# A change to a kernel

A Trainium2 kernel in raw Bass. Each change is traced through the code before it is run; then its result is given, and at the end why.

## The inputs

From the reference program:

~~~python
kernel_name = 'mk_gnn_resnorm_d4_gnn_r32_032b86'
~~~

The reference program's inputs, by name, type and shape:

~~~text
x: float32 [3125, 32]
src: int32 [100000]
dst: int32 [100000]
edge_attr_3: float32 [100000, 3]
edge_attr_32: float32 [100000, 32]
edge_attr_4: float32 [100000, 4]
edge_attr_5: float32 [100000, 5]
edge_weight: float32 [100000]
edge_weight1: float32 [100000, 1]
L1_gnn_W: float32 [6, 8, 8]
L2_gnn_W1: float32 [32, 64]
L2_gnn_b1: float32 [64]
L2_gnn_W2: float32 [64, 256]
L2_gnn_b2: float32 [256]
L2_gnn_si_w0: float32 [8, 8]
L2_gnn_si_w1: float32 [8, 8]
L3_gnn_Wq: float32 [32, 32]
L3_gnn_Wk: float32 [32, 32]
L3_gnn_Wv: float32 [32, 32]
L3_gnn_Wo: float32 [32, 32]
~~~

## The kernel

This version passes the check below. Parts that the changes do not touch are left out, as marked.

~~~python
from contextlib import ExitStack
import math
import numpy as np
import concourse.bass as bass
from concourse import mybir
F32 = mybir.dt.float32
I32 = mybir.dt.int32
BF16 = mybir.dt.bfloat16
ALU = mybir.AluOpType
ACT = mybir.ActivationFunctionType
AX = mybir.AxisListType
N, E, D = 3125, 100000, 32
P = 125
TE = E // P
T = 20
B = 2 * T
ITERS = TE // B
L = 128
H = -(-N // L)
# ... lines 20 to 22 left out
M = 8
HEADS, DH = 4, 8
HID = 64
GW = 15 * M
KV = 2 * D
# ... lines 28 to 33 stand in the diff
    def __init__(self, eng, sem):
        self.eng, self.sem, self.count, self.loop = eng, sem, 0, None
    def step(self, inst):
        inst.then_inc(self.sem, 1)
        self.count += 1
    def settle(self):
        if self.loop:
            i, per, first, _ = self.loop
            self.eng.wait_ge(self.sem, (i - first) * per + self.count)
        else:
            self.eng.wait_ge(self.sem, self.count)
    def enter(self, i, per, first=0):
        self.loop = (i, per, first, self.count)
    def leave(self, iters):
        _, per, _, base = self.loop
        assert self.count - base == per, (self.count - base, per)
        self.count, self.loop = base + iters * per, None
def gnn_kernel(nc, x, src, dst, ea3, ea32, ea4, ea5, ew, ew1, w_tp, w_mlp1, b_mlp1, w_mlp2,
               b_mlp2, si0, si1, wq, wk, wv, wo, out):
    ctx = ExitStack()
    with ctx:
        def sb(name, shape, dt=F32):
            return ctx.enter_context(nc.sbuf_tensor(name, shape, dt))
        def sem(name):
            return ctx.enter_context(nc.semaphore(name))
        def dram(name, shape, dt=F32):
            return nc.dram_tensor(name, shape, dt).ap()
        node_g = dram("node_g", (NPAD, GW))
        node_x = dram("node_x", (NPAD, D))
        node_kv = dram("node_kv", (NPAD, KV))
        node_q = dram("node_q", (NPAD, D))
# ... lines 65 to 70 stand in the diff
        wide = big[:, 0:T * 4 * M * M].rearrange("p (t i c) -> p t i c", t=T, i=M)
        at += T * 4 * M * M
# ... lines 73 to 85 left out
        hid = big[:, at:at + 2 * (T // 4) * P].rearrange("p (r n) -> p r n", r=2)
        at += 2 * (T // 4) * P
# ... lines 88 to 94 stand in the diff
        xg = sb("xg", [128, B * GW])
        rows0 = xg[:, 0:B * D].rearrange("p (t c) -> p t c", c=D)
        rows1 = xg[:, :].rearrange("p (t c) -> p t c", c=GW)
        rows3 = xg[:, 0:B * KV].rearrange("p (t c) -> p t c", c=KV)
        nodeout = xg[:, 0:H * GW].rearrange("p (h c) -> p h c", h=H)
        kvout = xg[:, 0:H * KV].rearrange("p (h c) -> p h c", h=H)
# ... lines 101 to 112 stand in the diff
        tmp = work[:, B * D:B * D + T * 24].rearrange("p (t c) -> p t c", c=24)
        tmp2 = work[:, B * D + T * 24:B * D + 2 * T * 24].rearrange("p (t c) -> p t c", c=24)
        shx = work[:, B * D + 2 * T * 24:B * D + 2 * T * 24 + 4 * T].rearrange("p (t c) -> p t c", c=4)
        qs = work[:, 0:B * D].rearrange("p (t c) -> p t c", c=D)
        qe = work[:, B * D:2 * B * D].rearrange("p (t c) -> p t c", c=D)
        sc_flat = sb("sc", [128, HEADS * TE])
# ... lines 119 to 134 stand in the diff
        end_c = sb("end_c", [128, H])
        start_c = sb("start_c", [128, H])
        end_i = sb("end_i", [128, H], I32)
        start_i = sb("start_i", [128, H], I32)
# ... lines 139 to 146 stand in the diff
        stretch = sb("stretch", [128, 1])
        brow = sb("brow", [H, L])
# ... lines 149 to 155 stand in the diff
        wmix = sb("wmix", [D, GW])
        w1blk = sb("w1blk", [128, 2, 128])
# ... lines 158 to 173 stand in the diff
        s_prev = sem("before_loaded")
        s_prev0 = sem("before_cleared")
        s_x = sem("x_loaded")
# ... lines 177 to 180 left out
        s_b2 = sem("b2_rows_split")
        s_b2m = sem("b2_rows_moved")
        s_const = sem("pool_constants_done")
        s_iota = sem("pool_iota_done")
        s_idx = [[sem(f"idx_loaded_{l}_{s}") for s in range(2)] for l in range(4)]
        s_gat = [[sem(f"rows_gathered_{l}_{s}") for s in range(2)] for l in range(4)]
        s_use = [[sem(f"rows_used_{l}_{s}") for s in range(2)] for l in range(4)]
        s_val = [sem(f"values_kept_{s}") for s in range(2)]
# ... lines 189 to 194 left out
        s_onehot = sem("onehots_ready")
        s_hist = sem("histogram_ready")
        s_zero = sem("zero_ready")
        s_qz = sem("qstart_cleared")
        v_done = sem("vector_done")
# ... lines 200 to 211 left out
        s_xn = sem("x_ready")
# ... lines 213 to 228 left out
        s_wu = sem("edge_weights_used")
# ... lines 230 to 235 stand in the diff
        SWID = [D, D, D, RW]
        ZERO_DMAS = TE * D // 800
        WBANKS = [0, 1, 2, 7]
        TQ = T // 4
# ... lines 240 to 245 stand in the diff
                wlist.append((wmix[M + j:M + j + 22:3, (first + n) * M:(first + n + 1) * M], w_tp[c, :, :]))
# ... lines 247 to 264 left out
        def _(sp):
            dst2 = dst.rearrange("(p t) -> p t", p=P)
            src2 = src.rearrange("(p t) -> p t", p=P)
            sums_v = sums.rearrange("(p t) c -> p t c", p=P)
            sums3_v = sums3.rearrange("(p t) c -> p t c", p=P)
            ef_v = ea32.rearrange("(p t) c -> p (t c)", p=P)
# ... lines 271 to 276 stand in the diff
            sp.dma_start(before[0:P, 1:2], dst2[:, 0:1], allow_slow_non_contiguous=True).then_inc(s_prev, 16)
            def node_rows(l):
                if l == 1:
                    sp.wait_ge(s_pc, NG)
                    sp.dma_start(node_g.rearrange("(h l) c -> l h c", l=L), nodeout).then_inc(s_nw, 16)
                elif l == 2:
                    sp.wait_ge(s_xn, 2)
                    sp.dma_start(node_x.rearrange("(h l) c -> l h c", l=L), xn[:, :, :]).then_inc(s_nw, 16)
                else:
                    sp.wait_ge(s_pc, 3 * NG)
                    sp.dma_start(node_kv.rearrange("(h l) c -> l h c", l=L), kvout).then_inc(s_nw, 16)
                    sp.dma_start(node_q.rearrange("(h l) c -> l h c", l=L), qout).then_inc(s_nw, 16)
# ... lines 289 to 302 stand in the diff
                            sp.dma_start(ef[0:P, s, :], ef_v[:, bass.ds((i * B + s * T) * D, T * D)]).then_inc(s_ef[s], 16)
                        if l == 3 and s == 0:
                            if not isinstance(i, int):
                                sp.wait_ge(s_qu, i)
                            sp.dma_start(qs[0:P, :, :].rearrange("p t c -> p (t c)"),
                                         qs_v[:, bass.ds(i * (B * D), B * D)]).then_inc(s_ql, 16)
# ... lines 309 to 328 left out
            with sp.Fori(0, TE // EB // 2) as i:
                for s in range(2):
                    sp.wait_ge(s_acc3[s], i + 1)
                    sp.dma_start(sums3_v[:, bass.ds((i * 2 + s) * EB, EB), :], accs[s][0:P, :, :]).then_inc(s_sum3[s], 16)
            sp.wait_ge(s_xn, 4)
            sp.dma_start(out[0:L * HF, :].rearrange("(h l) c -> l h c", l=L), xn[:, 0:HF, :]).then_inc(s_out, 16)
            sp.dma_start(out[L * HF:N, :], xn[0:REST, HF, :]).then_inc(s_out, 16)
            sp.wait_ge(s_out, 32)
        @block.gpsimd
        def _(pool):
# ... lines 339 to 347 stand in the diff
                               base=-127, pattern=[[0, 128]], channel_multiplier=1).then_inc(s_const, 1)
            for l in range(4):
                for s in range(2):
                    pool.sem_inc(s_use[l][s], 1)
            for s in range(2):
                pool.sem_inc(s_val[s], 1)
            tables = [x, node_g, node_x, node_kv]
            slots = [rows0, rows1, rows0, rows3]
            for l in range(4):
# ... lines 357 to 366 left out
                with pool.Fori(0, ITERS) as i:
                    for s in range(2):
                        pool.wait_ge(s_idx[l][s], i * 16 + 16)
                        pool.wait_ge(s_use[l][s], i + 1)
# ... lines 371 to 377 stand in the diff
                if l == 0:
                    pool.wait_ge(s_gidx, 1)
                if l < 3:
                    pool.wait_ge(s_sum, (l + 1) * ITERS * 16)
                else:
                    for s in range(2):
                        pool.wait_ge(s_sum3[s], TE // EB // 2 * 16)
# ... lines 385 to 389 left out
        def _(vec):
# ... lines 391 to 405 left out
            ch.step(vec.tensor_copy(iota_l[:, :], iota_i[:, :]))
# ... lines 407 to 414 stand in the diff
                                                   carry[0:P, f:f + 1], ALU.mult, ALU.add))
                ch.settle()
# ... lines 417 to 428 stand in the diff
                    ch.step(vec.tensor_copy(hilof[0:P, :, :], hilo[0:P, :, :]))
                    ch.settle()
                    ch.step(vec.tensor_tensor(hi_eq[0:P, :, :], iota_l[0:P, 0:H].unsqueeze(1).broadcast_to([P, T, H]),
                                              rep(hilof[0:P, 0, :], [P, T, H]), ALU.is_equal))
# ... lines 433 to 450 stand in the diff
            ch.step(vec.tensor_copy(tot[:, :], bank[0][:, 64:64 + H]))
# ... lines 452 to 455 left out
            vec.tensor_tensor(end_c[:, 1:H], hist[:, 1:H], cum[:, 0:H - 1], ALU.add).then_inc(s_hidx, 1)
# ... lines 457 to 469 left out
            ch.step(vec.scalar_tensor_tensor(spill[0:P, :], xg[0:P, 0:NPAD], edge_end[0:P, 0:1], spill[0:P, :],
# ... lines 471 to 477 stand in the diff
                ch.step(vec.tensor_scalar(wmix[:, M:8 * M], wmix[:, M:8 * M], 1 / math.sqrt(3), None, ALU.mult))
# ... lines 479 to 504 left out
            def layernorm(l):
# ... lines 506 to 516 left out
                vec.tensor_scalar(stat[:, 1, :], stat[:, 1, :], 1 / D, EPS, ALU.mult, ALU.add).then_inc(s_var, 1)
# ... lines 518 to 520 left out
                vec.tensor_tensor(xn[:, :, :], centred, rep(stat[:, 1, :], [L, H, D]), ALU.mult).then_inc(s_xn, 1)
# ... lines 522 to 527 stand in the diff
            a, d = math.sqrt(0.1), math.sqrt(1 / 30)
# ... lines 529 to 532 left out
            for jk in (0, 8):
                ch.step(vec.scalar_tensor_tensor(quad[0:P, :, jk], sh5[0:P, :, 2], -d, quad[0:P, :, jk], ALU.mult, ALU.add))
# ... lines 535 to 542 stand in the diff
                    r, m = rows1[0:P, here, :], msg[0:P, here, :]
                    sh = sh3[0:P, bass.ds(col, T), :]
                    ta, tb = tmp[0:P, :, :], tmp2[0:P, :, :]
                    ch.settle()
# ... lines 547 to 552 stand in the diff
                                              rep(sh, [P, T, 3, M]), ALU.mult))
                    ch.settle()
                    ch.step(vec.tensor_reduce(dots[0:P, :, :], ta.rearrange("p t (k o) -> p t o k", k=3), AX.X, ALU.add))
# ... lines 556 to 561 stand in the diff
                    ch.step(vec.tensor_tensor(m[:, :, M:D], m[:, :, M:D], ta, ALU.add))
                    ch.settle()
                    ch.step(vec.tensor_tensor(m[:, :, M:D], m[:, :, M:D], tb, ALU.subtract))
                    for j in range(3):
# ... lines 566 to 571 left out
                        else:
                            vec.tensor_tensor(by3(t_), g5, q3, ALU.mult).then_inc(s_use[1][s], 1)
                            vec.wait_ge(s_use[1][s], i + 2)
# ... lines 575 to 581 stand in the diff
                                          xn[:, :, M:D].rearrange("p h (o k) -> p h k o", k=3),
                                          rows[:, :, M:D].rearrange("p h (k o) -> p h k o", k=3), ALU.add))
            rows = summed(1)
            add_swapped(rows)
# ... lines 586 to 593 stand in the diff
                    r, m, w, pr, rd = rows0[0:P, here, :], msg[0:P, here, :], wide[0:P], prod[0:P], red[0:P, :, :]
# ... lines 595 to 614 left out
                    vec.wait_ge(s_wu, i * 2 + s + 2)
# ... lines 616 to 620 left out
                    ch.step(vec.tensor_tensor(m[:, :, 0:M], m[:, :, 0:M], rd[:, :, 2 * M:3 * M], ALU.add))
# ... lines 622 to 641 stand in the diff
                                                   qcarry[0:P, f:f + 1], ALU.mult, ALU.add))
                ch.settle()
                vec.tensor_copy(qcarry[0:P, :], qe[0:P, B - 1, :]).then_inc(s_qu, 1)
                vec.wait_ge(s_qu, i + 1)
# ... lines 646 to 658 stand in the diff
                for h in range(HEADS):
# ... lines 660 to 663 left out
            for s in range(2):
                vec.wait_ge(s_val[s], ITERS + 1)
# ... lines 666 to 736 left out
        def _(pe):
            def spilled(l):
                w, cols = SWID[l], SCOL[l]
                if l < 3:
                    pe.wait_ge(s_acc, (l + 1) * ITERS)
                    state = carry[0:P, 0:D]
                else:
                    pe.wait_ge(s_acc3[1], TE // EB // 2)
                    state = accs[1][0:P, EB - 1, :]
                for h in range(H):
                    n, c = (0, h) if h < cols else (1, h - cols)
# ... lines 748 to 753 stand in the diff
                    if g < NG:
                        if g >= 2:
                            pe.wait_ge(s_tc, call * NG + g - 1)
                        for k in range(min(4, H - 4 * g)):
                            last = pe.transpose(bank[3 + g % 2][0:D, k * L:(k + 1) * L], rows[:, 4 * g + k, :], ident[:, :])
                        last.then_inc(s_tp, 1)
                    if g:
# ... lines 761 to 764 left out
                        for k in range(min(4, H - 4 * j)):
                            h = 4 * j + k
                            last = pe.matmul(bank[5 + j % 2][:, k * w:(k + 1) * w], xT[0:D, h * L:(h + 1) * L], weights,
# ... lines 768 to 779 stand in the diff
            pe.transpose(bank[0][0:H, 128:256], end_c[:, :], ident[:, :]).then_inc(s_tback, 1)
            pe.wait_ge(s_bld, 48)
            pe.transpose(bank[0][:, 256:256 + H], brow[:, :], ident[0:H, 0:H]).then_inc(s_tback, 1)
            pe.wait_ge(s_gidx, 1)
            spilled(0)
# ... lines 785 to 790 stand in the diff
            pe.wait_ge(s_b2m, 48)
            pe.wait_ge(s_tc, 2 * NG)
            pe.wait_ge(s_pc, 2 * NG)
            with pe.Fori(0, ITERS) as i:
                for s in range(2):
                    pe.wait_ge(s_ef[s], i * 16 + 16)
                    for g in range(TQ):
                        place = bank[3][:, g * P:(g + 1) * P] if g < 4 else bank[4][:, 0:P]
                        last = pe.transpose(place, ef[0:P, s, g * 4 * D:(g + 1) * 4 * D], ident[0:P, 0:P])
# ... lines 800 to 803 left out
                    for r in range(2):
                        last = pe.matmul(bank[4][:, (1 + r) * 128:(1 + r) * 128 + P], w1blk[:, r, :], efT[:, 4 * P:5 * P],
# ... lines 806 to 808 left out
                    for j in range(PAIRS):
# ... lines 810 to 812 left out
                        for r in range(2):
                            o = bank[WBANKS[(s * PAIRS + j) % 4]][0:P, r * 256:(r + 1) * 256]
                            pe.matmul(o, ones3[:, 0:P], b2rows[:, :], start=True, stop=False)
                            last = pe.matmul(o, hid[q * HID:(q + 1) * HID, r, g * P:(g + 1) * P],
                                             w2[q * HID:(q + 1) * HID, :], start=False, stop=True)
                        last.then_inc(s_wp, 1)
            pe.wait_ge(s_wc, ITERS * 2 * PAIRS)
# ... lines 820 to 825 stand in the diff
            last.then_inc(s_tback, 1)
            pe.wait_ge(s_tail, 4)
            pe.transpose(bank[0][0:P, 0:HEADS], fT[:, 4, 0:P], ident[0:HEADS, 0:HEADS])
            pe.transpose(bank[0][0:P, HEADS:2 * HEADS], fT[:, 6, 0:P], ident[0:HEADS, 0:HEADS]).then_inc(s_tback, 1)
# ... lines 830 to 833 left out
        def _(act):
            act.dma_start(ew1_s[0:P, :], ew1.rearrange("(p t) c -> p (t c)", p=P)).then_inc(s_attr, 16)
# ... lines 836 to 841 stand in the diff
            for place, weights in wlist:
                act.dma_start(place, weights, allow_slow_non_contiguous=True).then_inc(s_wts, 16)
            act.wait_ge(s_zero, 1)
# ... lines 845 to 853 stand in the diff
            def evacuate(call):
                w = PROJ[call]
                for g in range(NG + 1):
                    if g < NG:
                        n = min(4, H - 4 * g)
                        act.wait_ge(s_tp, call * NG + g + 1)
                        act.copy(xT[0:D, 4 * g * L:(4 * g + n) * L], bank[3 + g % 2][0:D, 0:n * L]).then_inc(s_tc, 1)
                    if g:
                        j = g - 1
                        n = min(4, H - 4 * j)
                        hs = slice(4 * j, 4 * j + n)
                        got = bank[5 + j % 2][:, 0:n * w].rearrange("p (h c) -> p h c", c=w)
                        act.wait_ge(s_pj, call * NG + j + 1)
                        if call == 0:
                            act.copy(nodeout[:, hs, :], got).then_inc(s_pc, 1)
                        elif call == 2:
                            act.copy(kvout[:, hs, :], got[:, :, 0:KV])
# ... lines 871 to 878 stand in the diff
            with act.Fori(0, ITERS) as i:
                for s in range(2):
                    act.wait_ge(s_eft[s], i + 1)
                    act.copy(efT[:, 0:4 * P], bank[3][:, 0:4 * P]).then_inc(s_efc, 1)
                    act.copy(efT[:, 4 * P:5 * P], bank[4][:, 0:P]).then_inc(s_efc, 1)
# ... lines 884 to 889 left out
                    act.wait_ge(s_wu, i * 2 + s + 1)
                    for j in range(PAIRS):
                        act.wait_ge(s_wp, i * (2 * PAIRS) + s * PAIRS + j + 1)
                        t = 4 * (j // 2) + j % 2
                        act.copy(wide[0:P, t:t + 3:2, :, :].rearrange("p t i c -> p t (i c)"),
# ... lines 895 to 904 stand in the diff
            root(3)
# ... lines 906 to 923 left out
~~~

## The check

Each version is built for the chip and then run in the instruction-level simulator with its race detector on. The run must end, and the outputs must be finite and agree with the reference within bounds. A version can fail by a data race, a semaphore race, a deadlock, NaN or inf, wrong values, a read of memory that it has not written, or a refusal by the build. The simulator fills memory that was never written with NaN and refuses most reads of bytes that still belong to an earlier tile.

## Change 1, to the kernel above

~~~diff
--- before.py
+++ after.py
@@ -28,6 +28,12 @@
 RW = D + HEADS
 EB = 50
 EPS = 1e-5
+A, C, S = 7, 4, 3
+Q = 4
+LOOK = [2, 1, 0, 2]
+LOOKED = [2 * ITERS * sum(LOOK[:l]) for l in range(5)]
+GATHERED = [T - Q * g for g in LOOK]
+F16 = mybir.dt.float16
 BIG = 1e30
 DUMP = E
 class Chain:
@@ -65,6 +71,7 @@
         qstart = dram("qstart", (E + NPAD, D))
         sums = dram("sums", (E, D))
         sums3 = dram("sums3", (E, RW))
+        rcrow = dram("rcrow", (2, E), F16)
         bounds = dram("bounds", (1, NPAD + 1))
         big = sb("big", [128, 25600])
         at = 0
@@ -88,7 +95,14 @@
         sh5_flat = big[:, at:at + TE * 5]
         sh5 = sh5_flat.rearrange("p (t c) -> p t c", c=5)
         at += TE * 5
+        zero = big[:, at:at + 800]
+        at += 800
         assert at <= 25600
+        lo_le = big[:, 0:T * L // 2].bitcast(BF16).rearrange("p (t c) -> p t c", c=L)
+        hi_eq = big[:, 1280:1280 + T * H // 2].bitcast(BF16).rearrange("p (t c) -> p t c", c=H)
+        src_f = big[:, 2000:2000 + 3 * TE].rearrange("p (a t) -> p a t", a=3)
+        src_i = big[:, 4400:4400 + TE].bitcast(I32)
+        turned = big[:, 5200:5200 + 8 * P].bitcast(F16).rearrange("p (b a e) -> p b a e", b=8, a=2)
         quad = big[:, 0:9 * TE].rearrange("p (t c) -> p t c", c=9)
         xT = big[:, 0:NPAD]
         vals = big[:, :].rearrange("p (t c) -> p t c", c=D)
@@ -101,12 +115,14 @@
         qout = xg[:, H * KV:H * (KV + D)].rearrange("p (h c) -> p h c", h=H)
         centred = xg[:, 3000:3000 + H * D].rearrange("p (h c) -> p h c", h=H)
         squares = xg[:, 3800:3800 + H * D].rearrange("p (h c) -> p h c", h=H)
+        ends = xg[:, 0:H * RW]
+        si_s = xg[:, 1280:1280 + H * D].rearrange("p (h c) -> p h c", h=H)
         fwd = xg[:, 0:HEADS * TE].rearrange("p (h t) -> p h t", h=HEADS)
         acc2 = sb("acc2", [128, 2 * EB * RW])
         acc = acc2[:, 0:B * D].rearrange("p (t c) -> p t c", c=D)
         accs = [acc2[:, s * EB * RW:(s + 1) * EB * RW].rearrange("p (t c) -> p t c", c=RW) for s in range(2)]
-        lo_le = acc2[:, 1280:2560].bitcast(BF16).rearrange("p (t c) -> p t c", c=L)
-        hi_eq = acc2[:, 2560:2560 + T * H // 2].bitcast(BF16).rearrange("p (t c) -> p t c", c=H)
+        onehot = acc2[:, 1280:1280 + A * 250].bitcast(BF16).rearrange("p (a e) -> p a e", a=A)
+        masked = acc2[:, 3040:3540]
         bwd = acc2[:, 0:HEADS * TE].rearrange("p (h t) -> p h t", h=HEADS)
         work = sb("work", [128, 2 * B * D])
         msg = work[:, 0:B * D].rearrange("p (t c) -> p t c", c=D)
@@ -119,16 +135,25 @@
         sc = sc_flat[:, :].rearrange("p (h t) -> p h t", h=HEADS)
         sh3_flat = sc_flat[:, 0:TE * 3]
         sh3 = sh3_flat.rearrange("p (t c) -> p t c", c=3)
+        table = sb("table", [128, A, Q * P], F16)
+        parts = sb("parts", [128, A, S, C * D], BF16)
+        rc_f = sb("rc", [128, 2 * 2 * Q * P])
+        rc = [rc_f[:, s_ * 1000:(s_ + 1) * 1000].bitcast(F16).rearrange("p (a e) -> p a e", a=2) for s_ in range(2)]
+        red = rc_f[:, 0:T * 48].rearrange("p (t c) -> p t c", c=48)
+        stack_i = sb("stack_i", [128, D])
+        stack_mix = sb("stack_mix", [128, GW])
+        stack_kv = sb("stack_kv", [128, KV])
+        stacks = [stack_i, stack_mix, None, stack_kv]
+        pnum = sb("pnum", [128, 1 + A], I32)
+        cval = sb("cval", [128, 3])
         spill = sb("spill", [128, NPAD])
         keep = sb("keep", [128, TE])
         neg = sb("neg", [128, TE + 1])
         dst_i = neg[:, 0:TE].bitcast(I32)
         idx = [sb(f"idx{s}", [128, T], I32) for s in range(2)]
         carry = sb("carry", [128, RW])
-        qfirst = sb("qfirst", [128, D])
         before = sb("before", [128, 8], I32)
         beforef = sb("beforef", [128, 4])
-        ends = sb("ends", [128, H * RW])
         xn = sb("xn", [128, H, D])
         stat = sb("stat", [128, 2, H])
         has = sb("has", [128, H])
@@ -139,8 +164,6 @@
         tot = sb("tot", [128, H])
         hist = sb("hist", [128, H])
         cum = sb("cum", [128, H])
-        si_s = sb("si_s", [128, H, D])
-        red = sb("red", [128, T, 48])
         dots = sb("dots", [128, T, M])
         inits = sb("inits", [128, 2 * HEADS])
         packed = sb("packed", [128, 4, HEADS])
@@ -149,7 +172,7 @@
         hilo = sb("hilo", [128, 2, T], I32)
         hilof = sb("hilof", [128, 2, T])
         iota_l = sb("iota_l", [128, L])
-        iota_i = sb("iota_i", [128, L], I32)
+        iota_i = big[:, 6200:6200 + L].bitcast(I32)
         edge_end = sb("edge_end", [128, 2])
         ident = sb("ident", [128, 128])
         last_l = sb("last_l", [128, 128])
@@ -158,16 +181,15 @@
         w2 = sb("w2", [128, 4 * M * M])
         w2v = w2[:, :].rearrange("p (i c) -> p i c", i=M)
         b1 = sb("b1", [128, 1])
-        b2f = sb("b2f", [1, 4 * M * M])
+        b2f = sc_flat[0:1, 2784:2784 + 4 * M * M]
         b2fv = b2f[:, :].rearrange("p (i c) -> p i c", i=M)
-        b2p = sb("b2p", [1, 3, 4 * M * M], BF16)
+        b2p = sc_flat[0:1, 2400:2400 + 3 * 2 * M * M].bitcast(BF16).rearrange("p (k n) -> p k n", k=3)
         b2rows = sb("b2rows", [3, 4 * M * M], BF16)
         ones3 = sb("ones3", [3, 128], BF16)
         wsi = sb("wsi", [D, D])
         wkvq = sb("wkvq", [D, 3 * D])
         wos = sb("wos", [D, D])
-        zero = sb("zero", [128, 800])
-        fT = sb("fT", [HEADS, 7, 128])
+        fT = work[0:HEADS, 0:7 * 128].rearrange("h (a p) -> h a p", a=7)
         qcarry = sb("qcarry", [128, D])
         bank = [ctx.enter_context(nc.psum_tensor(f"bank{i}", [128, 512], F32)) for i in range(8)]
         s_dst = sem("dst_loaded")
@@ -230,6 +252,19 @@
         s_exp = sem("exponentials_ready")
         s_max = sem("maxima_subtracted")
         s_out = sem("out_written")
+        s_src = sem("src_loaded")
+        s_rcf = sem("src_split")
+        s_rct = sem("src_split_turned")
+        s_rcc = sem("src_turned_copied")
+        s_rcw = sem("rcrow_written")
+        s_rc = [sem(f"rc_loaded_{s}") for s in range(2)]
+        s_stk = sem("stacks_loaded")
+        s_parts = sem("parts_ready")
+        s_oh = sem("onehot_halves_ready")
+        s_lk = sem("candidates_summed")
+        s_mk = sem("candidates_masked")
+        s_lp = sem("rows_turned")
+        s_lc = sem("looked_up_rows_copied")
         NG = -(-H // 4)
         PROJ = [GW, D, 3 * D, D]
         SCOL = [16, 16, 16, 14]
@@ -240,6 +275,7 @@
         PAIRS = T // 2
         def rep(ap, dims):
             return ap.unsqueeze(len(ap.shape)).broadcast_to(dims)
+        RC0 = [0, 16 * ITERS, 0, 2 * 16 * ITERS]
         wlist = [(wmix[0:M, 0:M], w_tp[0, :, :]), (wmix[0:M, 7 * M:8 * M], w_tp[2, :, :])]
         for c, first, comps in ((1, 1, (0, 1, 2)), (3, 4, (0, 1, 2)), (4, 8, (1, 2, 0, 1)), (5, 12, (0, 1, 2))):
             for n, j in enumerate(comps):
@@ -271,6 +307,7 @@
             qs_v = qstart[0:E, :].rearrange("(p t) c -> p (t c)", p=P)
             bounds_hl = [bounds[0:1, k:k + NPAD].rearrange("a (h l) -> (a h) l", l=L) for k in range(2)]
             sp.dma_start(dst_i[0:P, :], dst2).then_inc(s_dst, 16)
+            sp.dma_start(src_i[0:P, :], src2).then_inc(s_src, 16)
             sp.dma_start(ew_s[0:P, :], ew.rearrange("(p t) -> p t", p=P)).then_inc(s_ew, 16)
             sp.wait_ge(s_prev0, 1)
             sp.dma_start(before[1:P, 0:1], dst2[0:P - 1, TE - 1:TE], allow_slow_non_contiguous=True).then_inc(s_prev, 16)
@@ -289,14 +326,38 @@
             for l in range(4):
                 if l:
                     for s in range(2):
-                        sp.wait_ge(s_gat[l - 1][s], ITERS * 16 * T)
+                        sp.wait_ge(s_gat[l - 1][s], ITERS * 16 * GATHERED[l - 1])
                 if l == 3:
                     sp.wait_ge(s_qw, 16 * H)
+                if l == 0:
+                    def rc_out():
+                        for b in range(8):
+                            for a in range(2):
+                                sp.dma_start(rcrow[a:a + 1, b * 100 * P:(b + 1) * 100 * P].rearrange("a (t e) -> (a t) e", e=P),
+                                             turned[0:100, b, a, :]).then_inc(s_rcw, 16)
+                        sp.wait_ge(s_rcw, 256)
+                if l == 3:
+                    sp.wait_ge(s_mk, LOOKED[3])
+                if l == 3:
+                    sp.wait_ge(s_wu, 2 * ITERS + 1)
+                def rc_in(i, s):
+                    n = Q * LOOK[l] * P
+                    if not isinstance(i, int):
+                        sp.wait_ge(s_mk, i * (2 * LOOK[l]) + (LOOKED[l] + (s - 1) * LOOK[l]))
+                    sp.dma_start(rc[s][:, :, 0:n],
+                                 rcrow[:, bass.ds((i * B + s * T + GATHERED[l]) * P, n)].partition_broadcast(128)).then_inc(s_rc[s], 16)
                 def loads(i):
                     for s in range(2):
                         if not isinstance(i, int):
-                            sp.wait_ge(s_gat[l][s], i * (16 * T))
+                            sp.wait_ge(s_gat[l][s], i * (16 * GATHERED[l]))
                         sp.dma_start(idx[s][0:P, :], src2[:, bass.ds(i * B + s * T, T)]).then_inc(s_idx[l][s], 16)
+                        if l == 0 and s == 1 and isinstance(i, int):
+                            sp.wait_ge(s_rcc, 16)
+                            rc_out()
+                            for k in range(2):
+                                rc_in(0, k)
+                        elif LOOK[l] and (l or not isinstance(i, int)):
+                            rc_in(i, s)
                         if l == 2:
                             if not isinstance(i, int):
                                 sp.wait_ge(s_eft[s], i)
@@ -339,9 +400,11 @@
             pool.iota(iota_i[:, :], [[1, L]], base=0, channel_multiplier=0).then_inc(s_iota, 1)
             pool.iota(before[:, 2:3], [[0, 1]], base=TE, channel_multiplier=TE).then_inc(s_iota, 1)
             pool.iota(start_i[:, :], [[L, H]], base=DUMP, channel_multiplier=1).then_inc(s_iota, 1)
+            pool.iota(pnum[:, 0:1], [[0, 1]], base=0, channel_multiplier=1).then_inc(s_iota, 1)
+            pool.iota(pnum[:, 1:1 + A], [[L, A]], base=0, channel_multiplier=1).then_inc(s_iota, 1)
             pool.memset(ident[:, :], 0.0).then_inc(s_iota, 1)
             pool.memset(last_l[:, :], 0.0).then_inc(s_iota, 1)
-            pool.wait_ge(s_iota, 5)
+            pool.wait_ge(s_iota, 7)
             pool.affine_select(out=ident[:, :], in_=ident[:, :], compare_op=ALU.not_equal, fill=1.0,
                                base=0, pattern=[[-1, 128]], channel_multiplier=1).then_inc(s_const, 1)
             pool.affine_select(out=last_l[:, :], in_=last_l[:, :], compare_op=ALU.not_equal, fill=1.0,
@@ -371,7 +434,7 @@
                         if l == 3:
                             pool.wait_ge(s_val[s], i + 1)
                         pool.sem_inc(s_begun, 1)
-                        for t in range(T):
+                        for t in range(GATHERED[l]):
                             pool.indirect_dma_start(slots[l][0:P, s * T + t, :], None, tables[l],
                                                     bass.IndirectOffsetOnAxis(ap=idx[s][0:P, t:t + 1], axis=0)
                                                     ).then_inc(s_gat[l][s], 16)
@@ -407,8 +470,85 @@
             ch.step(vec.tensor_copy(edge_end[:, 0:1], before[:, 2:3]))
             ch.step(vec.tensor_copy(start_c[:, :], start_i[:, :]))
             ch.settle()
+            vec.wait_ge(s_src, 16)
+            ch.step(vec.tensor_copy(src_f[0:P, 0, :], src_i[0:P, :]))
+            ch.step(vec.tensor_copy(cval[:, 0:1], pnum[:, 0:1]))
+            ch.step(vec.tensor_copy(table[:, :, :], rep(pnum[:, 1:1 + A], [128, A, Q * P])))
+            ch.step(vec.tensor_reduce(stack_i[:, :], ident[:, :].rearrange("p (c f) -> p f c", c=C), AX.X, ALU.add))
+            ch.step(vec.memset(parts[:, :, :, :], 0.0))
+            ch.settle()
+            ch.step(vec.tensor_scalar(src_f[0:P, 2, :], src_f[0:P, 0, :], float(L * A), None, ALU.is_ge))
+            ch.step(vec.tensor_scalar(cval[:, 1:2], cval[:, 0:1], float(D), None, ALU.is_ge))
+            for c in range(2, C):
+                ch.settle()
+                ch.step(vec.scalar_tensor_tensor(src_f[0:P, 2, :], src_f[0:P, 0, :], float(L * A * c), src_f[0:P, 2, :], ALU.is_ge, ALU.add))
+                ch.step(vec.scalar_tensor_tensor(cval[:, 1:2], cval[:, 0:1], float(D * c), cval[:, 1:2], ALU.is_ge, ALU.add))
+            ch.settle()
+            vec.scalar_tensor_tensor(src_f[0:P, 1, :], src_f[0:P, 2, :], -float(L * A), src_f[0:P, 0, :], ALU.mult, ALU.add).then_inc(s_rcf, 1)
+            def split(l):
+                if l:
+                    vec.wait_ge(s_lk, LOOKED[l])
+                def at_(k, a, c0, c1):
+                    return parts[:, 0:a, k, c0 * D:c1 * D].rearrange("p a (c f) -> p c a f", f=D)
+                views = [(slice(0, 21), 7, 0, 3), (slice(21, 25), 4, 3, 4)]
+                rest = squares
+                ch.settle()
+                for k in range(S):
+                    for hs, a, c0, c1 in views:
+                        from_ = (xn[:, hs, :] if k == 0 else rest[:, hs, :]).rearrange("p (c a) f -> p c a f", a=a)
+                        ch.step(vec.tensor_copy(at_(k, a, c0, c1), from_))
+                    ch.settle()
+                    if k < S - 1:
+                        for hs, a, c0, c1 in views:
+                            from_ = (xn[:, hs, :] if k == 0 else rest[:, hs, :]).rearrange("p (c a) f -> p c a f", a=a)
+                            ch.step(vec.tensor_tensor(rest[:, hs, :].rearrange("p (c a) f -> p c a f", a=a), from_,
+                                                      at_(k, a, c0, c1), ALU.subtract))
+                        ch.settle()
+                vec.memset(beforef[:, 3:4], 0.0).then_inc(s_parts, 1)
+            def onehots(l, i, s, g):
+                if g == 0:
+                    vec.wait_ge(s_rc[s], RC0[l] + i * 16 + 16)
+                n = i * (2 * LOOK[l]) + (LOOKED[l] + s * LOOK[l] + g)
+                if not isinstance(n, int) or n:
+                    vec.wait_ge(s_lk, n)
+                for a, b in ((0, 4), (4, A)):
+                    vec.tensor_tensor(onehot[:, a:b, :], rc[s][:, 0, g * Q * P:(g + 1) * Q * P].unsqueeze(1).broadcast_to([128, b - a, Q * P]),
+                                      table[:, a:b, :], ALU.is_equal).then_inc(s_oh, 1)
+            def mask(l, i, s, g):
+                n = i * (2 * LOOK[l]) + (LOOKED[l] + s * LOOK[l] + g)
+                vec.wait_ge(s_lk, n + 1)
+                if not isinstance(n, int) or n:
+                    vec.wait_ge(s_lp, n)
+                vec.scalar_tensor_tensor(masked[:, :], rc[s][:, 1, g * Q * P:(g + 1) * Q * P], cval[:, 1:2],
+                                         bank[3][:, 0:Q * P], ALU.is_equal, ALU.mult).then_inc(s_mk, 1)
+            def ahead(l, i, s, stage, last):
+                if LOOK[l] == 0 or (last and s == 1):
+                    return
+                i, s = (i, 1) if s == 0 else (i + 1, 0)
+                if stage == 0:
+                    onehots(l, i, s, 0)
+                elif stage == 1:
+                    mask(l, i, s, 0)
+                    if LOOK[l] == 2:
+                        onehots(l, i, s, 1)
+                elif LOOK[l] == 2:
+                    mask(l, i, s, 1)
+            def first_lookups(l):
+                for g in range(LOOK[l]):
+                    onehots(l, 0, 0, g)
+                    mask(l, 0, 0, g)
+            def bodies(l, body, per):
+                first = 0
+                if l == 0:
+                    body(0, False)
+                    first = 1
+                with vec.Fori(first, ITERS - 1) as i:
+                    ch.enter(i, per, first)
+                    body(i, False)
+                ch.leave(ITERS - 1 - first)
+                body(ITERS - 1, True)
             def scans(i, l):
-                if l or not isinstance(i, int):
+                if l or not isinstance(i, int) or i:
                     vec.wait_ge(s_sum, i * 16 + l * (ITERS * 16))
                 for f in range(D):
                     ch.step(vec.tensor_tensor_scan(acc[0:P, :, f], keep[0:P, bass.ds(i * B, B)], msg[0:P, :, f],
@@ -417,12 +557,18 @@
                 vec.tensor_copy(carry[0:P, 0:D], acc[0:P, B - 1, :]).then_inc(s_acc, 1)
                 vec.wait_ge(s_acc, i + (l * ITERS + 1))
             def gathered(l, s, i):
-                vec.wait_ge(s_gat[l][s], (i + 1) * (16 * T))
+                vec.wait_ge(s_gat[l][s], (i + 1) * (16 * GATHERED[l]))
+                if LOOK[l]:
+                    vec.wait_ge(s_lc, i * (2 * LOOK[l]) + (LOOKED[l] + (s + 1) * LOOK[l]))
             vec.wait_ge(s_ew, 16)
-            def weighted(i):
+            vec.wait_ge(s_x, 32)
+            split(0)
+            first_lookups(0)
+            def weighted(i, last):
                 for s in range(2):
                     col = i * B + s * T
                     here = slice(s * T, (s + 1) * T)
+                    ahead(0, i, s, 0, last)
                     ch.step(vec.tensor_scalar(hilo[0:P, 0, :], dst_i[0:P, bass.ds(col, T)], 7, None, ALU.arith_shift_right))
                     ch.step(vec.tensor_scalar(hilo[0:P, 1, :], dst_i[0:P, bass.ds(col, T)], L - 1, None, ALU.bitwise_and))
                     ch.settle()
@@ -433,18 +579,16 @@
                     vec.tensor_tensor(lo_le[0:P, :, :], iota_l[0:P, :].unsqueeze(1).broadcast_to([P, T, L]),
                                       rep(hilof[0:P, 1, :], [P, T, L]), ALU.is_ge).then_inc(s_onehot, 1)
                     gathered(0, s, i)
+                    ahead(0, i, s, 1, last)
                     vec.tensor_tensor(msg[0:P, here, :], rows0[0:P, here, :],
                                       rep(ew_s[0:P, bass.ds(col, T)], [P, T, D]), ALU.mult).then_inc(s_use[0][s], 1)
                     vec.wait_ge(s_hist, i * 2 + s + 1)
                     ch.step(vec.tensor_tensor(hist[:, :], hist[:, :], bank[0][:, 0:H], ALU.add))
+                    ahead(0, i, s, 2, last)
                 for s in range(2):
                     vec.wait_ge(s_use[0][s], i + 2)
                 scans(i, 0)
-            weighted(0)
-            with vec.Fori(1, ITERS) as i:
-                ch.enter(i, 2 * 5 + D, 1)
-                weighted(i)
-            ch.leave(ITERS - 1)
+            bodies(0, weighted, 2 * 5 + D)
             ch.settle()
             vec.tensor_copy(tot[:, :], hist[:, :]).then_inc(s_tail, 1)
             vec.wait_ge(s_tback, 1)
@@ -471,7 +615,6 @@
                                              ALU.is_gt, ALU.mult))
             ch.settle()
             vec.tensor_tensor(start_i[:, :], cum[:, :], start_c[:, :], ALU.add).then_inc(s_gidx, 1)
-            vec.wait_ge(s_x, 32)
             def weights():
                 alpha = 0.25
                 vec.wait_ge(s_wts, 16 * len(wlist))
@@ -522,6 +665,7 @@
             rows = summed(0)
             ch.step(vec.tensor_tensor(xn[:, :, :], xn[:, :, :], rows, ALU.add))
             layernorm(0)
+            split(1)
             ch.step(vec.memset(carry[:, :], 0.0))
             vec.wait_ge(s_pj, NG)
             vec.wait_ge(s_attr, 4 * 16)
@@ -535,8 +679,7 @@
             ch.settle()
             def by3(ap):
                 return ap.rearrange("p t (k o) -> p t k o", k=3)
-            with vec.Fori(0, ITERS) as i:
-                ch.enter(i, 2 * 17 + D)
+            def mixed(i, last):
                 for s in range(2):
                     col = i * B + s * T
                     here = slice(s * T, (s + 1) * T)
@@ -547,6 +690,7 @@
                     ch.step(vec.tensor_copy(shx[0:P, :, 0:2], sh[:, :, 1:3]))
                     ch.step(vec.tensor_copy(shx[0:P, :, 2:4], sh[:, :, 0:2]))
                     gathered(1, s, i)
+                    ahead(1, i, s, 0, last)
                     ch.step(vec.tensor_tensor(m, r[:, :, 0:4 * M], rep(ew1_s[0:P, bass.ds(col, T)], [P, T, D]), ALU.mult))
                     ch.step(vec.tensor_tensor(by3(ta), by3(r[:, :, 4 * M:7 * M]), rep(sh, [P, T, 3, M]), ALU.mult))
                     ch.step(vec.tensor_tensor(by3(tb), r[:, :, 7 * M:8 * M].unsqueeze(2).broadcast_to([P, T, 3, M]),
@@ -556,6 +700,7 @@
                     ch.step(vec.tensor_tensor(m[:, :, M:D], m[:, :, M:D], tb, ALU.add))
                     ch.settle()
                     ch.step(vec.tensor_tensor(m[:, :, 0:M], m[:, :, 0:M], dots[0:P, :, :], ALU.add))
+                    ahead(1, i, s, 1, last)
                     ch.step(vec.tensor_tensor(by3(ta), by3(r[:, :, 9 * M:12 * M]), rep(shx[0:P, :, 0:3], [P, T, 3, M]), ALU.mult))
                     ch.step(vec.tensor_tensor(by3(tb), by3(r[:, :, 8 * M:11 * M]), rep(shx[0:P, :, 1:4], [P, T, 3, M]), ALU.mult))
                     ch.settle()
@@ -575,7 +720,8 @@
                         ch.step(vec.tensor_tensor(m[:, :, M:D], m[:, :, M:D], t_, ALU.add))
                 ch.settle()
                 scans(i, 1)
-            ch.leave(ITERS)
+            first_lookups(1)
+            bodies(1, mixed, 2 * 17 + D)
             def add_swapped(rows):
                 ch.step(vec.tensor_tensor(xn[:, :, 0:M], xn[:, :, 0:M], rows[:, :, 0:M], ALU.add))
                 ch.step(vec.tensor_tensor(xn[:, :, M:D].rearrange("p h (o k) -> p h k o", k=3),
@@ -586,8 +732,7 @@
             layernorm(1)
             ch.step(vec.memset(carry[:, :], 0.0))
             ch.settle()
-            with vec.Fori(0, ITERS) as i:
-                ch.enter(i, 2 * 11 + D)
+            def weighed(i, last):
                 for s in range(2):
                     col = i * B + s * T
                     here = slice(s * T, (s + 1) * T)
@@ -622,20 +767,21 @@
                     ch.step(vec.tensor_tensor(m[:, :, M:D], m[:, :, M:D], tmp2[0:P, :, :], ALU.add))
                 ch.settle()
                 scans(i, 2)
-            ch.leave(ITERS)
+            first_lookups(2)
+            bodies(2, weighed, 2 * 11 + D)
             rows = summed(2)
             add_swapped(rows)
             ch.settle()
             vec.wait_ge(s_pc, 2 * NG)
             ch.step(vec.tensor_tensor(xn[:, :, :], xn[:, :, :], si_s[:, :, :], ALU.add))
             layernorm(2)
+            split(3)
             ch.step(vec.memset(carry[:, :], 0.0))
             ch.step(vec.memset(neg[:, :], 0.0))
             ch.settle()
             ch.step(vec.tensor_scalar(neg[0:P, 0:TE], keep[0:P, :], -1.0, BIG, ALU.add, ALU.mult))
             vec.wait_ge(s_qg, 16)
-            with vec.Fori(0, ITERS) as i:
-                ch.enter(i, D + 1 + 2)
+            def scored(i, last):
                 vec.wait_ge(s_ql, i * 16 + 16)
                 for f in range(D):
                     ch.step(vec.tensor_tensor_scan(qe[0:P, :, f], keep[0:P, bass.ds(i * B, B)], qs[0:P, :, f],
@@ -646,13 +792,17 @@
                 ch.step(vec.memset(beforef[:, 3:4], 0.0))
                 for s in range(2):
                     here = slice(s * T, (s + 1) * T)
+                    ahead(3, i, s, 0, last)
                     gathered(3, s, i)
                     ch.step(vec.tensor_tensor(rows3[0:P, here, 0:D], rows3[0:P, here, 0:D], qe[0:P, here, :], ALU.mult))
+                    ahead(3, i, s, 1, last)
                     ch.settle()
                     vec.tensor_reduce(sc[0:P, :, bass.ds(i * B + s * T, T)].rearrange("p h t -> p t h"),
                                       rows3[0:P, here, 0:D].rearrange("p t (h d) -> p t h d", h=HEADS),
                                       AX.X, ALU.add).then_inc(s_use[3][s], 1)
-            ch.leave(ITERS)
+                    ahead(3, i, s, 2, last)
+            first_lookups(3)
+            bodies(3, scored, D + 1 + 2)
             for s in range(2):
                 vec.wait_ge(s_use[3][s], ITERS + 1)
             def maxima(first_f, first_b):
@@ -748,6 +898,29 @@
                     last = pe.matmul(bank[1 + n][:, c * w:(c + 1) * w], spill[0:P, h * L:(h + 1) * L], state,
                                      start=True, stop=True)
                 last.then_inc(s_spill, 1)
+            def lookup(l, i, s, g):
+                n = i * (2 * LOOK[l]) + (LOOKED[l] + s * LOOK[l] + g)
+                for half, (a0, a1) in enumerate(((0, 4), (4, A))):
+                    pe.wait_ge(s_oh, n * 2 + half + 1)
+                    for a in range(a0, a1):
+                        for k in range(S):
+                            last = pe.matmul(bank[3][:, 0:Q * P], parts[:, a, k, :], onehot[:, a, :],
+                                             start=(a == 0 and k == 0), stop=(a == A - 1 and k == S - 1))
+                last.then_inc(s_lk, 1)
+                pe.wait_ge(s_mk, n + 1)
+                w = stacks[l].shape[1]
+                for j in range(Q):
+                    last = pe.matmul(bank[5 + (s * LOOK[l] + g) % 2][0:P, j * w:(j + 1) * w], masked[:, j * P:(j + 1) * P],
+                                     stacks[l][:, :], start=True, stop=True)
+                last.then_inc(s_lp, 1)
+            def lookups(l):
+                pe.wait_ge(s_parts, (1, 2, 0, 3)[l])
+                with pe.Fori(0, ITERS) as i:
+                    for s in range(2):
+                        for g in range(LOOK[l]):
+                            lookup(l, i, s, g)
+                        if l == 0:
+                            count(i, s)
             def project(call, rows, weights):
                 w = PROJ[call]
                 for g in range(NG + 1):
@@ -768,12 +941,19 @@
                                              start=True, stop=True)
                         last.then_inc(s_pj, 1)
             pe.wait_ge(s_const, 2)
-            with pe.Fori(0, ITERS) as i:
-                for s in range(2):
-                    pe.wait_ge(s_onehot, i * 2 + s + 1)
-                    for t in range(T):
-                        last = pe.matmul(bank[0][:, 0:H], lo_le[0:P, t, :], hi_eq[0:P, t, :], start=(t == 0), stop=(t == T - 1))
-                    last.then_inc(s_hist, 1)
+            pe.wait_ge(s_rcf, 1)
+            for b in range(8):
+                if b >= 2:
+                    pe.wait_ge(s_rcc, 2 * (b - 1))
+                for a in range(2):
+                    pe.transpose(bank[5 + b % 2][0:100, a * 128:a * 128 + P], src_f[0:P, 1 + a, b * 100:(b + 1) * 100],
+                                 ident[0:P, 0:P]).then_inc(s_rct, 1)
+            def count(i, s):
+                pe.wait_ge(s_onehot, i * 2 + s + 1)
+                for t in range(T):
+                    last = pe.matmul(bank[0][:, 0:H], lo_le[0:P, t, :], hi_eq[0:P, t, :], start=(t == 0), stop=(t == T - 1))
+                last.then_inc(s_hist, 1)
+            lookups(0)
             pe.wait_ge(s_tail, 1)
             pe.matmul(bank[0][:, 64:64 + H], last_l[:, :], tot[:, :], start=True, stop=True).then_inc(s_tback, 1)
             pe.wait_ge(s_hidx, 1)
@@ -785,6 +965,8 @@
             pe.wait_ge(s_b2, 1)
             pe.wait_ge(s_xn, 1)
             project(0, xn, wmix[:, :])
+            pe.wait_ge(s_stk, 16 * 8)
+            lookups(1)
             spilled(1)
             pe.wait_ge(s_xn, 2)
             project(1, xn, wsi[:, :])
@@ -820,6 +1002,7 @@
             spilled(2)
             pe.wait_ge(s_xn, 3)
             project(2, xn, wkvq[:, :])
+            lookups(3)
             pe.wait_ge(s_tail, 3)
             for k in range(4):
                 last = pe.transpose(bank[0][0:HEADS, k * 128:k * 128 + P], packed[0:P, k, :], ident[0:P, 0:P])
@@ -836,6 +1019,10 @@
             act.dma_start(sh3_flat[0:P, :], ea3.rearrange("(p t) c -> p (t c)", p=P)).then_inc(s_attr, 16)
             act.dma_start(sh4_flat[0:P, :], ea4.rearrange("(p t) c -> p (t c)", p=P)).then_inc(s_attr, 16)
             act.dma_start(sh5_flat[0:P, :], ea5.rearrange("(p t) c -> p (t c)", p=P)).then_inc(s_attr, 16)
+            for b in range(8):
+                act.wait_ge(s_rct, 2 * b + 2)
+                for a in range(2):
+                    act.copy(turned[0:100, b, a, :], bank[5 + b % 2][0:100, a * 128:a * 128 + P]).then_inc(s_rcc, 1)
             act.wait_ge(s_wclr, 4)
             act.dma_start(xn[:, 0:HF, :], x[0:L * HF, :].rearrange("(h l) c -> l h c", l=L)).then_inc(s_x, 16)
             act.dma_start(xn[0:REST, HF, :], x[L * HF:N, :]).then_inc(s_x, 16)
@@ -845,9 +1032,15 @@
             cleared = qstart[0:E, :].rearrange("(p t) c -> p (t c)", p=P)
             for r in range(ZERO_DMAS):
                 act.dma_start(cleared[:, r * 800:(r + 1) * 800], zero[0:P, :]).then_inc(s_qz, 16)
-            act.wait_ge(s_b2, 1)
-            for k in range(3):
-                act.dma_start(b2rows[k:k + 1, :], b2p[:, k, :]).then_inc(s_b2m, 16)
+            def copies(l, i, s):
+                for g in range(LOOK[l]):
+                    w = stacks[l].shape[1]
+                    n = i * (2 * LOOK[l]) + (LOOKED[l] + s * LOOK[l] + g)
+                    t = s * T + GATHERED[l] + g * Q
+                    act.wait_ge(s_use[l][s], i + 1)
+                    act.wait_ge(s_lp, n + 1)
+                    act.copy([rows0, rows1, None, rows3][l][0:P, t:t + Q, :],
+                             bank[5 + (s * LOOK[l] + g) % 2][0:P, 0:Q * w].rearrange("p (t c) -> p t c", c=w)).then_inc(s_lc, 1)
             def root(l):
                 act.wait_ge(s_var, l + 1)
                 act.activation(stat[:, 0, :], stat[:, 1, :], ACT.Sqrt).then_inc(s_std, 1)
@@ -871,8 +1064,20 @@
                             act.copy(qout[:, hs, :], got[:, :, KV:3 * D]).then_inc(s_pc, 1)
                         else:
                             act.copy(si_s[:, hs, :], got).then_inc(s_pc, 1)
+            with act.Fori(0, ITERS) as i:
+                for s in range(2):
+                    copies(0, i, s)
+            act.wait_ge(s_b2, 1)
+            for k in range(3):
+                act.dma_start(b2rows[k:k + 1, :], b2p[:, k, :]).then_inc(s_b2m, 16)
+            for c in range(C):
+                act.dma_start(stack_mix[c * D:(c + 1) * D, :], wmix[:, :]).then_inc(s_stk, 16)
+                act.dma_start(stack_kv[c * D:(c + 1) * D, :], wkvq[:, 0:KV]).then_inc(s_stk, 16)
             root(0)
             evacuate(0)
+            with act.Fori(0, ITERS) as i:
+                for s in range(2):
+                    copies(1, i, s)
             root(1)
             evacuate(1)
             act.sem_inc(s_wu, 1)
@@ -895,10 +1100,19 @@
                                  bank[WBANKS[(s * PAIRS + j) % 4]][0:P, :].rearrange("p (t c) -> p t c", t=2)).then_inc(s_wc, 1)
             root(2)
             evacuate(2)
-            with act.Fori(0, ITERS) as i:
-                for s in range(2):
-                    act.wait_ge(s_gat[3][s], (i + 1) * (16 * T))
-                    act.copy(vals[0:P, bass.ds(i * B + s * T, T), :], rows3[0:P, s * T:(s + 1) * T, D:KV]).then_inc(s_val[s], 1)
+            def keep_values(i, s):
+                act.wait_ge(s_gat[3][s], (i + 1) * (16 * GATHERED[3]))
+                act.wait_ge(s_lc, i * (2 * LOOK[3]) + (LOOKED[3] + (s + 1) * LOOK[3]))
+                act.copy(vals[0:P, bass.ds(i * B + s * T, T), :], rows3[0:P, s * T:(s + 1) * T, D:KV]).then_inc(s_val[s], 1)
+            copies(3, 0, 0)
+            with act.Fori(0, ITERS - 1) as i:
+                keep_values(i, 0)
+                copies(3, i, 1)
+                keep_values(i, 1)
+                copies(3, i + 1, 0)
+            keep_values(ITERS - 1, 0)
+            copies(3, ITERS - 1, 1)
+            keep_values(ITERS - 1, 1)
             act.wait_ge(s_max, 1)
             act.activation(sc[0:P], sc[0:P], ACT.Exp).then_inc(s_exp, 1)
             evacuate(3)
~~~

### Trace

1. Hunks in order.
 - Constants: LOOK=[2,1,0,2], LOOKED=[0,80,120,120,200], GATHERED=[12,16,20,12]; DRAM `rcrow`.
 - `big`: `zero`, `lo_le`, `hi_eq`, `src_f`, `src_i`, `turned`, `iota_i` are laid over it.
 - `xg`: `ends` and `si_s` move in. `acc2`: `onehot`, `masked`.
 - New: `table`, `parts`, `rc_f` (with `red`), stacks, `pnum`, `cval`. `b2f`/`b2p` move to `sc_flat`, `fT` to `work`.
 - Thirteen semaphore names. sp: `rc_out`, `rc_in`. pool: two more iotas, fewer gathers.
 - vec: `split`, `onehots`, `mask`, `ahead`, `bodies`. pe: transposes and `lookups` on banks 3, 5, 6. act: `turned`, stacks, `copies`, `keep_values`.

2. Shapes. `lo_le` takes big[0:1280], `hi_eq` 1280:1530, `src_f` 2000:4400, `src_i` 4400:5200, `turned` 5200:6200, `iota_i` 6200:6328, all disjoint. In `acc2`, `acc` ends at 1280, `onehot` at 3030, `masked` is 3040:3540, below 2*50*36=3600. `b2p` is 384 words at 2400:2784 and `b2f` ends at 3040, above `sh3`'s 2400 and below 3200. All fit.

3. Is the lookup arithmetic right? src = 896c + rem, with rem = 128a + l, and `table[p,a]` = p+128a. Node h = 7c + a matches views (0:21, a=7) and (21:25, a=4); the rest of `parts` is zeroed by `vec.memset(parts...)`. rem is at most 895, exact in fp16. Three bf16 pieces hold an fp32 value. Bank 3 holds 128x500 sums; the mask keeps rows of block c; the stack matrix then gives x, x@wmix or x@wkv. Widths 4*120=480, 4*64 and 4*32 each fit one 512-column bank. The values are sound.

4. `rcrow`: 8 blocks of 100*125 fill 100000 elements per row; 16 DMAs give 256, matching `sp.wait_ge(s_rcw, 256)`; `s_rcc` reaches 16. `rc_in` for (i,0) waits on LOOKED+(2i-1)*LOOK, which is the completed masks of (i-1,0); (i,1) waits for those of (i-1,1). `s_rc` bases 0, 320, 640 fit 20 trips a layer.

5. Deadlock in layer 0? pe runs lookup(i,s,0), lookup(i,s,1), `count(i,s)`. vec prepares g0 of the next half, supplies `s_onehot`, waits for the gather and `s_lc`, then masks. The next lookup's pe work follows `count(i,s)`, whose one-hots are already issued. First trip: `first_lookups(0)` supplies n=0,1. Last: `last and s == 1` returns. Counts close at LOOKED[1]=80; no cycle appears.

6. `bodies` calls `enter(i, per, first)` and `leave(ITERS-1-first)`; `ahead` adds no `ch.step`, so `per` stays 2*5+D and so on. `scans` now skips its wait only at integer 0, so the peeled trip 19 waits properly.

7. Banks 5 and 6 across lookups: in layer 1 the mask of n+1 follows `gathered`, which waits for `s_lc` of n, so pe's bank write n+1 follows act's copy n. In layer 0 the same holds per pair. At layer 1's start, pe's first write to bank 5 follows project(0), whose last group (j=6) act reads from bank 5. pe has no wait on `s_pc` there; an order could come through `s_rc` if sp's `node_rows(1)` precedes `loads(0)`, and that call is in left-out lines. Open, not counted.

8. `rc` against `red`: sp waits for `s_wu` 41 and `s_qw`, and the q scatter depends on the projection after layernorm(2), which follows the last `red` read. Ordered.

9. New vec reads of `pnum` and `ident` in setup: the pool increments `s_iota` seven times and `s_const` afterwards. vec's own wait before `iota_l` is left out, so whether it covers them cannot be told.

10. `split` uses `rest = squares`, which is xg[3800:4600]. Who else touches those columns? In layer 0 the gathers use rows0, 0:1280, so split(0) is clear. For split(3) rows3 covers 0:2560: clear.

11. For split(1): rows1 is all of `xg`, 120 columns per t. Slot s=1, t=0..15 is gathered into columns 2400:4320. That overlaps `squares` at 3800:4320 (t from 11 on). What orders `split(1)` before that gather?
 - vec: `layernorm(0)` ends with `.then_inc(s_xn, 1)`, then `split(1)` writes and reads `rest`, and only then increments `s_parts`.
 - pe: `pe.wait_ge(s_xn, 1)`, `project(0, xn, wmix[:, :])`. `s_parts` is waited on later, in `lookups(1)`.
 - act: `evacuate(0)` raises `s_pc`. sp: `sp.wait_ge(s_pc, NG)` then writes `node_g` and raises `s_nw`.
 - pool: waits on `s_idx[1][1]` at 16 and `s_use[1][1]` at 1, the latter met by the pool's own initial increment.

12. Could another edge cover it? `s_idx[1]` comes from `loads(0)`, waiting on layer 0 gathers. `rc_in(0,s)` for l=1 does not wait for `s_parts`. `s_use[1]` gets its next increment in vec's first trip, protecting trip 1 onward, not trip 0. `s_pc` descends from `s_xn`, raised before `split(1)`. The printed waits contain no vec increment after the split reaching the pool's trip 0. The pool's left-out per-layer preamble is unchanged, and the earlier kernel only needed layernorm's use of `squares` finished, which `s_xn` gives.

13. In time the split is some ten vec operations, while the gather waits for a projection and a DRAM store, so values would likely survive; but nothing orders the accesses. The Trainium skill's architecture overview says engines run independently and meet only at semaphores, so the split and the gather remain unordered.

14. Layer 3: `copies(3, i+1, 0)` follows `keep_values(i,0)`, and `s_use[3]` gates the slot; `gathered` waits for `s_lc`. The slot handoff holds.

15. Weighing: the arithmetic, counts and loop ends hold. The strongest fault is `rest = squares` in `split(1)` against trip 0 of the layer 1 gathers into `rows1`, slot 1; the bank 5 and `pnum`/`ident` questions depend on unseen lines. The forecast is a data race in SBUF, reported by the detector although the numbers may be right; an unseen wait in the pool's preamble is the main doubt.

Verdict before the run: it fails with a data race (chance of passing: 33 in 100).

### Result

The version failed with a data race.

~~~text
RaceCondition: Single-core race (core 0)
READ(xn) without proper synchronization with prior op WRITE(xn) which is DVE instruction #1263, but this READ is only synchronized with DVE instructions through #1262.
Prior Instruction I-1681 : DVE TensorTensor wait:S[vector_done]>=908 out=[dt.float32@xn_set:[[800, 128], [1, 800]]] in=[dt.float32@xg_set+3000:[[4800, 128], [1, 800]], dt.float32@stat_set+25:[[50, 128], [1, 25], [0, 32]]] op=AluOpType.mult  update:S[x_ready]++1
Current Instruction I-1684 : DVE TensorCopy wait:S[vector_done]>=908 out=[dt.bfloat16@parts_set:[[2688, 128], [32, 3], [384, 7], [1, 32]]] in=[dt.float32@xn_set:[[800, 128], [1, 672]]]  update:S[vector_done]++1
~~~

## Trying a fix

`split(1)` copies `xn` into `parts` (I-1684). `layernorm(0)`'s last multiply (I-1681) writes `xn` and increments `s_xn`, not the chain, so `ch.settle()`'s `vector_done` wait at 908 omits DVE #1263 and covers only through #1262. The new call to `split` set this off; `split(3)` repeats it. A repair needs `s_xn >= l` in `split`.

Three neighbours may also lack edges. Step 11's gather may overwrite `squares`; `node_rows(1)` can await `s_parts`, since that gather likely awaits `s_nw`. `copies(1)` and `copies(3)` overwrite columns of `nodeout`, `kvout` and `qout` with no `s_nw` wait of their own for their stores. `lookups(1)` reuses bank 5 with no `s_pc` wait of its own. Unseen waits may cover the last two; explicit waits order them anyway.

~~~diff
--- before.py
+++ after.py
@@ -316,4 +316,5 @@
                 if l == 1:
                     sp.wait_ge(s_pc, NG)
+                    sp.wait_ge(s_parts, 2)
                     sp.dma_start(node_g.rearrange("(h l) c -> l h c", l=L), nodeout).then_inc(s_nw, 16)
                 elif l == 2:
@@ -489,4 +490,5 @@
                 if l:
                     vec.wait_ge(s_lk, LOOKED[l])
+                    vec.wait_ge(s_xn, l)
                 def at_(k, a, c0, c1):
                     return parts[:, 0:a, k, c0 * D:c1 * D].rearrange("p a (c f) -> p c a f", f=D)
@@ -967,4 +969,5 @@
             project(0, xn, wmix[:, :])
             pe.wait_ge(s_stk, 16 * 8)
+            pe.wait_ge(s_pc, NG)
             lookups(1)
             spilled(1)
@@ -1076,4 +1079,5 @@
             root(0)
             evacuate(0)
+            act.wait_ge(s_nw, 16)
             with act.Fori(0, ITERS) as i:
                 for s in range(2):
@@ -1105,4 +1109,5 @@
                 act.wait_ge(s_lc, i * (2 * LOOK[3]) + (LOOKED[3] + (s + 1) * LOOK[3]))
                 act.copy(vals[0:P, bass.ds(i * B + s * T, T), :], rows3[0:P, s * T:(s + 1) * T, D:KV]).then_inc(s_val[s], 1)
+            act.wait_ge(s_nw, 64)
             copies(3, 0, 0)
             with act.Fori(0, ITERS - 1) as i:
~~~

`s_xn` is 1 after `layernorm(0)` and 3 after `layernorm(2)`, so the waits match both splits. `s_parts` is 2 after `split(1)`, and the printed stores bring `s_nw` to 16, 32 and 64. None of these events needs the work held behind its wait, so a deadlock is unlikely. The main risk is another race in layers 1 to 3, which the run never reached, or an unseen `s_nw` increment. Passing is more likely than not. Chance of passing: 74 in 100.

The patched version passed the check.

The run confirms that the patched version meets the check's orders; it was not run on a chip. `vec.wait_ge(s_xn, l)` cures the reported race. The other four waits were not tested alone, so none is proven necessary. That `s_nw` gates the pool is a guess at left-out lines; that no held work feeds the waits is borne out, since the run ended. The try's "A repair needs" is too strong: a settle that counts a Vector step placed between the write and the read would also cover the write. `node_rows(1)` can no longer overlap the end of `split(1)`. The lookup design stays.

## Why change 1 failed

For the checker, a Vector read after a Vector write of the same bytes needs an explicit drain between them or a wait that covers the write, on the semaphore that it raises or on an event ordered after it; the message shows the write not covered, and the Trainium skill's Vector engine page agrees that the DRAIN after every op does not make such a read safe. Before the change, Vector's next printed use of `xn` was `add_swapped`, after `summed(1)`, whose waits are left out.

A chip is unclear: one intervening operation cured the page's stale reads, and this first copy takes columns 0 to 671 of 800.

The trace in hindsight. The forecast was right, but by a wrong cause. Step 11 quoted the deciding `.then_inc(s_xn, 1)` yet followed only `rest`, and never asked what orders the copy's read of `xn`. Step 15's "The strongest fault is `rest = squares`" is false as a ranking: the reported pair is on `xn`. Columns 2400:4320 against `squares` at 3800:4600 recount correctly. That second fault is likely real but was not reported, and step 12 rested partly on the pool's left-out preamble; the patched version holds `node_rows(1)` for `s_parts`, so its pass does not show whether the fault was there. Step 8's scatter dependence also rested on left-out lines. The pass settles step 9's `pnum`/`ident` doubt for the checker only, with those lines unchanged. It leaves step 7's bank 5 doubt open, because `pe.wait_ge(s_pc, NG)` was added there. No step asked what keeps `copies(1)` and `copies(3)` behind the stores of `nodeout`, `kvout` and `qout`; the waits on `s_nw` were added there, so the pass leaves that open too.

To carry over. When new Vector code is placed right after a Vector write that signals its own semaphore, check that the new read waits on that semaphore or on an event ordered after the write, or follows an explicit drain behind the write, because a settle whose last counted step comes before the write does not cover it.
